# A change to a kernel

A Trainium2 kernel in raw Bass. Each change is traced through the code before it is run; then its result is given, and at the end why.

## The inputs

From the reference program:

~~~python
kernel_name = 'mk_decoder_preln_d1_seqx_r4_d9ed11'
~~~

The reference program's inputs, by name, type and shape:

~~~text
x: float32 [64, 128, 256]
ctx_1024: float32 [64, 128, 256]
L0_attn_qkv_w: float32 [256, 768]
L0_attn_qkv_b: float32 [768]
L0_attn_rq_w: float32 [256, 64]
L0_attn_rq_b: float32 [64]
L0_attn_rkv_w: float32 [256, 128]
L0_attn_rkv_b: float32 [128]
L0_attn_rout_w: float32 [64, 256]
L0_attn_rout_b: float32 [256]
L0_attn_out_w: float32 [256, 256]
L0_attn_out_b: float32 [256]
L0_attn_gl_w: float32 [16, 1]
L0_attn_gr_w: float32 [16, 1]
L0_xattn_Wq: float32 [256, 256]
L0_xattn_bq: float32 [256]
L0_xattn_Wk: float32 [256, 256]
L0_xattn_bk: float32 [256]
L0_xattn_Wv: float32 [256, 256]
L0_xattn_bv: float32 [256]
L0_xattn_gamma: float32 [256]
L0_xattn_beta: float32 [256]
L0_ffn_slot_init: float32 [64, 256]
L0_ffn_slot_scale: float32 [64, 1]
L0_ffn_w1: float32 [128, 512]
L0_ffn_b1: float32 [128]
L0_ffn_w2: float32 [64, 128]
L0_ffn_b2: float32 [64]
L0_ffn_gru_wih: float32 [768, 256]
L0_ffn_gru_whh: float32 [768, 256]
L0_ffn_gru_bih: float32 [768]
L0_ffn_gru_bhh: float32 [768]
L0_ffn_wv: float32 [256, 256]
L0_ffn_bv: float32 [256]
L0_ffn_wo: float32 [256, 256]
L0_ffn_bo: float32 [256]
L0_ffn_tau: float32 [1]
~~~

## The kernel

This version passes the check below. Parts that the changes do not touch are left out, as marked.

~~~python
from contextlib import ExitStack
import concourse.bass as bass
from concourse import mybir
F32 = mybir.dt.float32
BF16 = mybir.dt.bfloat16
ALU = mybir.AluOpType
ACT = mybir.ActivationFunctionType
AX = mybir.AxisListType
B, S, D = 64, 128, 256
C = D // 128
H, HD = 16, 16
LH, LAT = 4, S // 2
# ... lines 13 to 16 left out
PT = 2 * S
# ... lines 18 to 21 left out
SLOTS, TOPK = 64, 8
# ... lines 23 to 28 left out
class At:
    def __init__(self, i, off, by=2):
        self.i, self.off, self.by = i, off, by
    @property
    def row(self):
# ... lines 34 to 37 left out
    def back(self, k=1):
        return At(self.i, self.off - k, self.by)
# ... lines 40 to 45 left out
    def count(self, per, k):
        return self.i * (self.by * per) + (self.off * per + k)
    def turn(self, per, k):
        return self.i * (self.by // 2 * per) + (self.off // 2 * per + k)
def wait(eng, sem, value):
    if isinstance(value, int) and value <= 0:
        return
    eng.wait_ge(sem, value)
# ... lines 54 to 61 left out
def decoder(nc, a, out):
    with ExitStack() as ctx:
        def sem(name):
            return ctx.enter_context(nc.semaphore(name))
        def sb(name, shape, dt=F32):
            return ctx.enter_context(nc.sbuf_tensor(name, shape, dt))
        score_banks = ctx.enter_context(nc.psum_tensor("score_banks", [128, 4, 512], F32))
        bank = [score_banks[:, b, :] for b in range(4)]
        bank += [ctx.enter_context(nc.psum_tensor(f"bank{b}", [128, 512], F32)) for b in range(4, 8)]
        x_sb = sb("x_sb", [128, B, D])
        ident = sb("ident", [128, 128])
        ident_bf = sb("ident_bf", [128, 128], BF16)
        with ExitStack() as kept:
            cross = CrossWeights(nc, kept)
            with ExitStack() as scope:
                attentions(nc, scope, sem, a, bank, x_sb, ident, ident_bf, cross)
            slot_weights = SlotWeights(nc, kept, sem, a)
# ... lines 79 to 85 stand in the diff
            return scope.enter_context(nc.sbuf_tensor(name, shape, dt))
        G = 3 * D
        self.w1 = sb("w1", [128, 2 * C, 128])
        self.b1 = sb("b1", [128, 1])
        self.w2 = sb("w2", [128, SLOTS])
        self.b2 = sb("b2", [128, SLOTS])
# ... lines 92 to 99 left out
        self.b_o = sb("b_o", [128, D])
        self.slot_init = sb("slot_init", [128, D])
        self.slot_scale = sb("slot_scale", [128, 1])
        self.loaded = sem("f_weights_loaded")
# ... lines 104 to 109 left out
    def load(self, sp):
# ... lines 111 to 114 left out
        for k in range(2):
            half = slice(SLOTS * k, SLOTS * k + SLOTS)
            for tile, src in self.slot:
                sp.dma_start(tile[half, :], src).then_inc(self.loaded, 16)
class CrossWeights:
    def __init__(self, nc, scope):
        def sb(name, shape, dt=F32):
            return scope.enter_context(nc.sbuf_tensor(name, shape, dt))
# ... lines 123 to 135 left out
def attentions(nc, scope, sem, a, bank, x_sb, ident, ident_bf, cross):
    def sb(name, shape, dt=F32):
        return scope.enter_context(nc.sbuf_tensor(name, shape, dt))
# ... lines 139 to 163 left out
    xn = sb("xn", [128, 2, D])
# ... lines 165 to 204 left out
    x_bias = sb("x_bias", [128, 2, D])
# ... lines 206 to 208 left out
    pool_turn, sp_turn = sem("pool_turn"), sem("sp_turn")
    loaded, gate_loaded, cross_loaded = sem("weights_loaded"), sem("gate_weights_loaded"), sem("cross_weights_loaded")
    cross_made = sem("cross_consts_made")
    made, made_v = sem("consts_made_pool"), sem("consts_made_dve")
    def by_head(x):
        return x.rearrange("p (h n) -> p h n", n=HD + 1)
    with nc.Block() as block:
# ... lines 216 to 232 left out
        def _(sp):
            sp.dma_start(x_sb[:, 0:4, :], a["x"].rearrange("s p d -> p s d")[:, 0:4, :]).then_inc(loaded, 16)
# ... lines 235 to 248 left out
        def _(dve):
# ... lines 250 to 263 left out
            for w, g, products in terms:
                n = w.shape[1]
                nc.vector.tensor_tensor(products.rearrange("p c (h n) -> p c h n", n=HD), w[:, :, :, 0:HD],
                                        g[:].unsqueeze(1).unsqueeze(1).to_broadcast([128, n, H, HD]),
                                        ALU.mult).then_inc(made_v, 1)
            nc.vector.tensor_tensor(tmp[1][:, 1, :].rearrange("p (h n) -> p h n", n=HD),
                                    w_rout[:, 0:D].rearrange("p (h n) -> p h n", n=HD),
                                    gate_r[:].unsqueeze(1).to_broadcast([128, H, HD]), ALU.mult).then_inc(made_v, 1)
# ... lines 272 to 289 left out
            nc.vector.tensor_tensor(cross.b_k[:], cross.b_qk[:, 2:4].unsqueeze(1).to_broadcast([128, 2, 2]),
                                    cross.row_half[:].unsqueeze(2).to_broadcast([128, 2, 2]),
                                    ALU.mult).then_inc(cross_made, 1)
# ... lines 293 to 296 left out
        def _(pool):
# ... lines 298 to 315 left out
            nc.gpsimd.tensor_copy(ident_bf[:], ident[:]).then_inc(made, 1)
# ... lines 317 to 319 left out
    attn_phase(nc, sem, locals(), local=True)
def attn_phase(nc, sem, t, local):
    ph = 0 if local else 1
    P = "ab"[ph]
    a, bank, x_sb, ident, ident_bf = t["a"], t["bank"], t["x_sb"], t["ident"], t["ident_bf"]
    var_eps, minus_half, eps, pool_turn, sp_turn = (
# ... lines 326 to 328 left out
    (ctx_in, stats, moments, rstd, xn, xn_t, ctx_t, qk_f, qk_rest, qk_part, lat_f, lat_raw, lat_rest, lat_part) = (
        t[k] for k in ("ctx_in", "stats", "moments", "rstd", "xn", "xn_t", "ctx_t", "qk_f", "qk_rest", "qk_part",
                       "lat_f", "lat_raw", "lat_rest", "lat_part"))
# ... lines 332 to 337 left out
    (tmp, z_local, z_remote, gate_z, gate_t, gate, mix_t, x_bias, q_tok, lat_rows) = (
        t[k] for k in ("tmp", "z_local", "z_remote", "gate_z", "gate_t", "gate", "mix_t", "x_bias", "q_tok", "lat_rows"))
# ... lines 340 to 342 left out
    tr_bank, proj_bank, score_bank, av_bank, back_bank, out_bank = (
# ... lines 344 to 349 left out
    def s(name):
        return None if name in (only_context if local else only_local) else sem(f"{P}_{name}")
# ... lines 352 to 377 left out
    out_filled, xb_ready, x_done = s("out_filled"), s("xb_ready"), s("x_done")
# ... lines 379 to 386 left out
    with nc.Block() as block:
        @block.sync
        def _(sp):
            def load(at):
# ... lines 391 to 396 left out
                sp.dma_start(dst, source[:, bass.ds(at.row, 2), :]).then_inc(x_loaded[at.par], 16)
# ... lines 398 to 400 left out
            def step(at):
                p = at.par
                wait(sp, av_filled, at.count(GROUPS, -GROUPS))
                if at.off >= 2:
                    sp.sem_inc(sp_turn, 1)
# ... lines 406 to 409 left out
                for what, part in order:
                    if what != "lat" and part == 0:
                        wait(sp, q_ready if what == "q" else k_ready, at.count(1, 1))
# ... lines 413 to 444 left out
        def _(pe):
# ... lines 446 to 487 left out
            def project_lat(at):
                pe.wait_ge(q_ready, at.count(1, 1))
                project(proj_bank[0][:, 0:PT], lambda c: w_lat[:, c, :], xn_t).then_inc(lat_filled, 1)
# ... lines 491 to 599 left out
            def back(at, tt):
                pe.wait_ge(av_ready, at.count(2, tt + 1))
                if tt == 1:
                    pe.wait_ge(attn_ready, at.count(2, 1))
                elif local:
                    wait(pe, mixT_ready, at.count(1, 0))
                else:
                    qT = 2 if at.off + 1 < NPAIR or not isinstance(at.i, int) else 1
                    pe.wait_ge(qT_ready, at.count(1, qT))
                for g in range(4):
                    mm = pe.transpose(back_bank[:, 128 * g:128 * g + 128], av_t[tt][:, g, :], ident[:])
                mm.then_inc(back_filled, 1)
# ... lines 612 to 620 left out
            def project_out(at):
# ... lines 622 to 627 left out
                mm.then_inc(out_filled, 1)
# ... lines 629 to 669 left out
        def _(act):
            def copy_xn(at):
                act.wait_ge(xnT_filled, at.count(1, 1))
                wait(act, v_filled if local else q_filled, at.count(2 if local else 1, 0))
                nc.scalar.activation(xn_t[:].rearrange("p c t -> p (c t)"), tr_bank[:],
                                     ACT.Copy).then_inc(xnT_ready, 1)
            def copy_ctx(at):
                act.wait_ge(ctxT_filled, at.count(1, 1))
                wait(act, v_filled, at.count(2, 0))
                nc.scalar.activation(ctx_t.rearrange("p c t -> p (c t)"), out_bank[:],
                                     ACT.Copy).then_inc(ctxT_ready, 1)
            def step(at):
                prev, old, following = at.back(), at.back(2), at.back(-1)
                def copy_lat_t(tt):
                    act.wait_ge(lpT_filled, prev.count(2, tt + 1))
                    wait(act, lo_filled, prev.count(1, 0))
                    nc.scalar.activation(lat_pt[tt][:].rearrange("p h t -> p (h t)"), (tr_bank, out_bank)[tt][:],
                                         ACT.Copy).then_inc(lpT_ready, 1)
# ... lines 688 to 743 left out
                def exp(g):
# ... lines 745 to 1007 left out
        def _(pool):
# ... lines 1009 to 1017 left out
            def mask_weights(at, g):
                pool.wait_ge(exp_done, at.count(GROUPS, g + 1))
                pool.sem_inc(pool_turn, 1)
# ... lines 1021 to 1025 left out
            def bias_x(at):
                wait(pool, x_done, at.count(1, 0))
                nc.gpsimd.tensor_tensor(x_bias[:], x_pair(at), b_out[:].unsqueeze(1).to_broadcast([128, 2, D]),
                                        ALU.add).then_inc(xb_ready, 1)
# ... lines 1030 to 1034 left out
            def mix(at):
                pool.wait_ge(mix_step, at.count(2, 1))
                pool.wait_ge(gate_ready, at.count(1, 1))
                nc.gpsimd.tensor_tensor(heads(tmp[0]), heads(tmp[2]),
                                        gate[:].rearrange("p t h -> p (t h)").unsqueeze(2)
                                        .to_broadcast([128, 2 * H, HD]), ALU.mult).then_inc(mix_step, 1)
# ... lines 1041 to 1050 left out
            def scale_normed(at):
                pool.wait_ge(norm_ready, at.count(1, 1))
                nc.gpsimd.tensor_tensor(tmp[2][:], tmp[1][:], gamma[:].unsqueeze(1).to_broadcast([128, 2, D]),
                                        ALU.mult).then_inc(mix_step, 1)
# ... lines 1055 to 1059 left out
            def lat_weights(at):
                pool.wait_ge(lsum_step, at.count(3, 3))
                wait(pool, lpT_filled, at.count(2, 0))
                nc.gpsimd.tensor_tensor(
# ... lines 1064 to 1066 left out
                    .to_broadcast([128, 2 * LH, LAT, 2]), ALU.mult).then_inc(lp_ready, 1)
# ... lines 1068 to 1095 left out
def cross_attention(nc, scope, sem, a, score_banks, bank, x_sb, ident, ident_bf, cross, slot_weights):
    def sb(name, shape, dt=F32):
        return scope.enter_context(nc.sbuf_tensor("c_" + name, shape, dt))
    def s(name):
        return sem("c_" + name)
# ... lines 1101 to 1109 left out
    xn = sb("xn", [128, 2, D])
# ... lines 1111 to 1145 left out
    shift_step, x_done, pool_turn = s("shift_step"), s("x_done"), s("pool_turn")
# ... lines 1147 to 1150 left out
    with nc.Block() as block:
        @block.sync
        def _(sp):
            def load(at):
                wait(sp, ctxT_filled, at.count(1, -1))
                wait(sp, ctx_loaded[at.par], at.turn(16, 0))
                sp.dma_start(ctx_in[at.par][:], source[:, bass.ds(at.row, 2), :]).then_inc(ctx_loaded[at.par], 16)
# ... lines 1158 to 1164 left out
            sp.wait_ge(slot_weights.loaded, slot_weights.all_loaded)
# ... lines 1166 to 1268 left out
            def back(at, tt):
                pe.wait_ge(av_ready, at.count(2, tt + 1))
                if tt == 0:
                    pe.wait_ge(qT_ready, at.count(1, 2 if more(at) else 1))
                else:
                    pe.wait_ge(attn_ready, at.count(2, 1))
                for g in range(4):
                    mm = pe.transpose(back_bank[:, 128 * g:128 * g + 128], av_t[tt][:, g, :], ident[:])
                mm.then_inc(back_filled, 1)
# ... lines 1278 to 1313 left out
        def _(act):
            def copy_xn(at):
                act.wait_ge(xnT_filled, at.count(1, 1))
                wait(act, q_filled, at.count(1, 0))
                nc.scalar.activation(xn_t[:].rearrange("p c t -> p (c t)"), xT_bank[:],
                                     ACT.Copy).then_inc(xnT_ready, 1)
            def copy_ctx(at):
                act.wait_ge(ctxT_filled, at.count(1, 1))
                wait(act, v_filled, at.count(1, 0))
                nc.scalar.activation(ctx_t[:].rearrange("p c t -> p (c t)"), ctxT_bank[:],
                                     ACT.Copy).then_inc(ctxT_ready, 1)
            def evac_k(at):
                act.wait_ge(k_filled, at.count(1, 1))
                wait(act, sct_filled, at.count(2, -2))
                for half in range(2):
                    for e in range(2):
                        ins = nc.scalar.activation(k_z[at.par][half][:, e, :], k_bank[:, e * PT:e * PT + PT], ACT.Relu,
                                                   bias=cross.b_k[:, half, e:e + 1],
                                                   scale=cross.row_half[:, half:half + 1])
# ... lines 1333 to 1353 left out
            def copy_max(at, tt):
                act.wait_ge(maxT_filled, at.count(2, tt + 1))
                wait(act, sct_filled, at.count(2, tt - 1))
                nc.scalar.activation(max_t[:, tt, :], maxT_bank[:].bitcast(BF16)[:, 0:128],
                                     ACT.Copy).then_inc(maxT_ready, 1)
            def exp(at, tt):
                act.wait_ge(sct_filled, at.count(2, tt + 1))
                wait(act, av_filled, at.count(2, tt - 1))
                for g in range(4):
                    nc.scalar.activation(probs_t[tt][:, 4 * g:4 * g + 4, :].rearrange("p j q -> p (j q)"),
                                         score_banks[:, g, :], ACT.Exp, scale=SCALE).then_inc(exp_done, 1)
            def evac_av(at, tt):
                act.wait_ge(av_filled, at.count(2, tt + 1))
                wait(act, back_filled, at.count(2, tt - 1))
                nc.scalar.activation(av_t[tt][:].rearrange("p g t -> p (g t)"), av_bank[:],
                                     ACT.Copy).then_inc(av_ready, 1)
# ... lines 1370 to 1396 left out
        def _(dve):
# ... lines 1398 to 1431 left out
            def bias_v(at):
                dve.wait_ge(v_filled, at.count(1, 1))
                wait(dve, v_relu, at.count(1, 0))
                nc.vector.tensor_tensor(v_raw[:], v_bank[:].rearrange("p (t d) -> p t d", t=2),
                                        cross.b_v[:].unsqueeze(1).to_broadcast([128, 2, D]), ALU.add).then_inc(v_ready, 1)
            def normalise(at, tt):
# ... lines 1438 to 1441 left out
                nc.vector.reciprocal(inv[:, tt, :], sums[:, tt, :]).then_inc(sum_step, 1)
                dve.wait_ge(sum_step, at.count(4, 2 * tt + 2))
                wait(dve, sum_ready, at.count(1, 0))
                nc.vector.tensor_tensor(attn[:, tt, :].rearrange("p (h n) -> p h n", n=HD), src[:, :, 0:HD],
                                        inv[:, tt, :].unsqueeze(2).to_broadcast([128, H, HD]),
                                        ALU.mult).then_inc(attn_ready, 1)
# ... lines 1448 to 1501 left out
        def _(pool):
# ... lines 1503 to 1513 left out
            def mask_weights(at, tt):
                for g in range(4):
                    pool.wait_ge(exp_done, at.count(8, 4 * tt + g + 1))
                    pool.sem_inc(pool_turn, 1)
# ... lines 1518 to 1525 left out
            def scale_normed(at):
                pool.wait_ge(norm_ready, at.count(1, 1))
                nc.gpsimd.tensor_tensor(scaled[:], normed[:], cross.gamma[:].unsqueeze(1).to_broadcast([128, 2, D]),
                                        ALU.mult).then_inc(shift_step, 1)
# ... lines 1530 to 1545 left out
                    out_deviation(old)
                if second.real:
                    x_deviation(second)
# ... lines 1549 to 1555 stand in the diff
    PS = 2 * SLOTS
    NOT_CHOSEN = -3e38
    tau_abs = sb("tau_abs", [128, 1])
    inv_tau = sb("inv_tau", [128, 1])
    bv_cols = sb("bv_cols", [128, C, 128])
    slot0 = sb("slot0", [128, D])
    slot0_t = sb("slot0_t", [128, C, PS])
    mean_w = sb("mean_w", [SLOTS, 1])
    slot_mean = sb("slot_mean", [128, C])
    b1_all = sb("b1_all", [128, 1])
    h_gates = sb("h_gates", [128, G])
    rz_const = sb("rz_const", [128, 2 * D])
# ... lines 1568 to 1574 stand in the diff
    rstd = sb("f_rstd", [128, 2])
    minus_half = sb("f_minus_half", [128, 2])
    eps = sb("f_eps", [128, 2])
    XW = D + 1
    xn_all = sb("f_xn", [128, 4, 2, XW])
    xn = [xn_all[:, i, :, :] for i in range(4)]
    xn_t = sb("f_xn_t", [128, C, PT])
    h_t = sb("h_t", [128, PT])
    logits = sb("logits", [128, 2, SLOTS])
    top = sb("top", [128, 2, TOPK])
    rest = sb("rest", [128, 2, SLOTS])
    neg_top = sb("neg_top", [128, 2])
    expd = sb("expd", [128, 2, SLOTS])
# ... lines 1588 to 1596 stand in the diff
    gi_t = sb("gi_t", [128, C, PS])
    rz = sb("rz", [128, 2 * D])
    rz_t = sb("rz_t", [128, 2 * D])
# ... lines 1600 to 1602 left out
    n_out = sb("n_out", [128, D])
    h_n = sb("h_n", [128, D])
    z_hn = sb("z_hn", [128, D])
# ... lines 1606 to 1612 stand in the diff
        @block.vector
        def _(dve):
# ... lines 1615 to 1631 stand in the diff
            dve.wait_ge(prep_p, 2)
            nc.vector.tensor_copy(slot_mean[:], bank[1][:, 0:C]).then_inc(prep_v, 1)
            dve.wait_ge(prep_p, 3)
            nc.vector.tensor_tensor(b1_all[:], bank[2][:, 0:1], w.b1[:], ALU.add).then_inc(prep_v, 1)
# ... lines 1636 to 1653 stand in the diff
            for c in range(C):
# ... lines 1655 to 1661 stand in the diff
            for lo, hi, b in ((0, 512, 3), (512, G, 4)):
                for c in range(C):
                    mm = pe.matmul(bank[b][:, 0:hi - lo], slot0_t[:, c, :], w.w_hh[:, c, lo:hi], start=(c == 0), stop=(c == C - 1))
            mm.then_inc(prep_p, 1)
            for d in range(C):
                for c in range(C):
                    pe.matmul(bank[5][:, D * d:D * d + D], w.wv[:, c, 128 * d:128 * d + 128], w.wo[:, c, :],
                              start=(c == 0), stop=(c == C - 1), skip_group_check=True)
# ... lines 1670 to 1689 stand in the diff
    LAST = 4
    with nc.Block() as block:
        @block.sync
        def _(sp):
            def step(at):
                give = at.back(4)
                if give.real:
                    sp.wait_ge(y_ready, give.count(1, 1))
                    sp.dma_start(dest[:, bass.ds(give.row, 2), :], y[give.par][:]).then_inc(stored[give.par], 16)
            pairs(sp, step, LAST, by=BY)
            for k in range(2):
                sp.wait_ge(stored[k], 16 * (NPAIR // 2))
        @block.tensor
        def _(pe):
# ... lines 1704 to 1712 stand in the diff
                pe.wait_ge(hid_ready, at.count(1, 1))
                wait(pe, logit_ready, at.count(1, 0))
                for tt in range(2):
                    mm = pe.matmul(logit_bank[:, SLOTS * tt:SLOTS * tt + SLOTS], h_t[:, S * tt:S * tt + S], w.w2[:],
                                   start=True, stop=True, skip_group_check=True)
                mm.then_inc(logit_filled, 1)
            def transpose_x(at):
                pe.wait_ge(xn_ready, at.count(1, 1))
                wait(pe, xnT_ready, at.count(1, 0))
                for tt in range(2):
                    for c in range(C):
                        mm = pe.transpose(tr_bank[:, c * PT + tt * S:c * PT + tt * S + S],
                                          xn[at.off % BY][:, tt, 128 * c:128 * c + 128], ident[:])
                mm.then_inc(xnT_filled, 1)
# ... lines 1727 to 1732 stand in the diff
            def transpose_slots(at):
                pe.wait_ge(slot_ready, at.count(1, 1))
                wait(pe, val_ready, at.count(1, 0))
                for c in range(C):
                    mm = pe.transpose(new_bank[:, PS * c:PS * c + PS], slot_new[:, 128 * c:128 * c + 128], ident[:])
                mm.then_inc(newT_filled, 1)
            def slot_values(at):
                pe.wait_ge(newT_ready, at.count(1, 1))
# ... lines 1741 to 1756 stand in the diff
                for lo, hi, b in ((0, 2 * D, 0), (2 * D, G, 1)):
                    for c in range(C):
                        mm = pe.matmul(gate_bank[b][:, 0:hi - lo], gi_t[:, c, :], w.w_ih[:, c, lo:hi],
                                       start=(c == 0), stop=(c == C - 1))
# ... lines 1761 to 1776 stand in the diff
        @block.scalar
        def _(act):
            def copy_xn(at):
                act.wait_ge(xnT_filled, at.count(1, 1))
                wait(act, hid_filled, at.count(1, 0))
                nc.scalar.activation(xn_t[:].rearrange("p c t -> p (c t)"), tr_bank[:], ACT.Copy).then_inc(xnT_ready, 1)
            def copy_slots(at):
                act.wait_ge(newT_filled, at.count(1, 1))
                wait(act, val_filled, at.count(1, 0))
                nc.scalar.activation(slot_new_t[:].rearrange("p c n -> p (c n)"), new_bank[:, 0:C * PS],
                                     ACT.Copy).then_inc(newT_ready, 1)
            def gelu(at):
                act.wait_ge(hid_filled, at.count(1, 1))
# ... lines 1790 to 1799 stand in the diff
                nc.scalar.activation(gi_t[:].rearrange("p c n -> p (c n)"), in_bank[:, 0:C * PS],
                                     ACT.Copy).then_inc(giT_ready, 1)
            def exp(at):
                act.wait_ge(negtop_ready, at.count(1, 1))
                wait(act, alpha_ready, at.count(2, 0))
                for tt in range(2):
                    ins = nc.scalar.activation(expd[:, tt, :], logits[:, tt, :], ACT.Exp, bias=neg_top[:, tt:tt + 1])
                ins.then_inc(exp_ready, 1)
            def gates(at):
                act.wait_ge(rz_ready, at.count(1, 1))
                wait(act, slot_ready, at.count(1, 0))
                nc.scalar.activation(rz_t[:], rz[:], ACT.Tanh, scale=0.5).then_inc(rz_tanh, 1)
            def candidate(at):
                act.wait_ge(n_in_ready, at.count(1, 1))
# ... lines 1814 to 1821 stand in the diff
        @block.vector
        def _(dve):
            def x_rows(at, tt):
                return x_sb[:, bass.ds(at.row + tt, 1), :].rearrange("p s d -> p (s d)")
# ... lines 1826 to 1833 left out
            def norm_scale(at):
                dve.wait_ge(ln_scaled, at.count(1, 1))
                wait(dve, in_filled, at.count(1, 1 - BY))
                for tt in range(2):
                    ins = nc.vector.tensor_scalar(xn[at.off % BY][:, tt, 0:D], x_rows(at, tt), moments[:, tt, 0:1],
                                                  rstd[:, tt:tt + 1], ALU.subtract, ALU.mult)
                ins.then_inc(xn_ready, 1)
# ... lines 1841 to 1859 stand in the diff
                for tt in range(2):
                    ins = nc.vector.max(top[:, tt, :], logits[:, tt, :])
# ... lines 1862 to 1868 stand in the diff
            def route_weights(at):
                dve.wait_ge(pick_step, at.count(4, 1))
                dve.wait_ge(exp_ready, at.count(1, 1))
                for tt in range(2):
                    ins = nc.vector.scalar_tensor_tensor(chosen[:, tt, :], rest[:, tt, :], NOT_CHOSEN, expd[:, tt, :],
                                                         ALU.is_le, ALU.mult)
                ins.then_inc(pick_step, 1)
                dve.wait_ge(pick_step, at.count(4, 2))
                nc.vector.tensor_reduce(chosen_sum[:], chosen[:], AX.X, ALU.add).then_inc(pick_step, 1)
# ... lines 1878 to 1886 stand in the diff
                wait(dve, rz_tanh, at.count(1, 0))
# ... lines 1888 to 1897 stand in the diff
                nc.vector.tensor_tensor(n_in[:], gate_bank[1][:, 0:D], r_hn_c[:], ALU.add).then_inc(n_in_ready, 1)
            def new_slots(at):
                dve.wait_ge(hn_ready, at.count(1, 1))
                nc.vector.scalar_tensor_tensor(z_hn[:], rz_t[:, D:2 * D], 1.0, h_n[:], ALU.add,
                                               ALU.mult).then_inc(zhn_ready, 1)
                dve.wait_ge(zhn_ready, at.count(1, 1))
                wait(dve, newT_filled, at.count(1, 0))
                nc.vector.scalar_tensor_tensor(slot_new[:], z_hn[:], 0.5, n_out[:], ALU.mult,
                                               ALU.add).then_inc(slot_ready, 1)
            def step(at):
                following, second = at.back(-1), at.back(-2)
                norms = at.real and following.real
                routed, fed, updated, given = (at.back(k) for k in (1, 2, 3, 4))
# ... lines 1911 to 1944 stand in the diff
            norm_scale(At(0, 0))
            dve.wait_ge(ln_step, 2)
            norm_stats(At(0, 1))
            pairs(dve, step, LAST, ahead=1, by=BY)
        @block.gpsimd
        def _(pool):
# ... lines 1951 to 1955 left out
            def reset_gate(at):
                pool.wait_ge(rz_tanh, at.count(1, 1))
                nc.gpsimd.tensor_tensor(r_hn[:], rz_t[:, 0:D], half_hn[:], ALU.mult).then_inc(rhn_step, 1)
                pool.wait_ge(rhn_step, at.count(1, 1))
                wait(pool, n_in_ready, at.count(1, 0))
                nc.gpsimd.tensor_tensor(r_hn_c[:], r_hn[:], n_const[:], ALU.add).then_inc(rhn_ready, 1)
            def old_less_candidate(at):
# ... lines 1963 to 1981 stand in the diff
    import numpy as np
    import concourse.bacc as bacc
    from concourse import mybir as mb
    from concourse.bass_utils import run_bass_kernel_spmd
    given = {k: np.asarray(v) for k, v in inputs.items()}
    def attn(name):
        return given["L0_attn_" + name]
    def xattn(name):
        return given["L0_xattn_" + name]
    def ffn(name):
        return given["L0_ffn_" + name]
# ... lines 1993 to 2036 left out
~~~

## The check

Each version is built for the chip and then run in the instruction-level simulator with its race detector on. The run must end, and the outputs must be finite and agree with the reference within bounds. A version can fail by a data race, a semaphore race, a deadlock, NaN or inf, wrong values, a read of memory that it has not written, or a refusal by the build. The simulator fills memory that was never written with NaN and refuses most reads of bytes that still belong to an earlier tile. The race detector takes semaphore waits and drains, with what follows from them, as order. Queue order serves between TensorE's matmuls and transposes, except in the row-tile case below; on another engine it does not order a compute instruction's write after an earlier compute instruction's read, whatever the distance. It also counts as data races, when nothing orders them, two engines on one PSUM bank and 32-partition quadrant, reads included; two matmuls from different row tiles of one tiling mode into one bank and quadrant; and two Pool instructions in which different Q7 cores both read or both write the same 16 partitions, the cores being counted from each operand's start partition. A wait on an engine's compute instruction covers its earlier compute instructions. Most reads of SBUF or PSUM bytes last written under another tensor's name are refused, padding included.

## Change 1, to the kernel above

~~~diff
--- before.py
+++ after.py
@@ -79,7 +79,7 @@
             with ExitStack() as scope:
                 cross_attention(nc, scope, sem, a, score_banks, bank, x_sb, ident, ident_bf, cross, slot_weights)
             with ExitStack() as scope:
-                slots(nc, scope, sem, a, out, bank, x_sb, ident, slot_weights)
+                slots(nc, scope, sem, a, out, score_banks, bank, x_sb, ident, slot_weights)
 class SlotWeights:
     def __init__(self, nc, scope, sem, a):
         def sb(name, shape, dt=F32):
@@ -1549,7 +1549,7 @@
             x_deviation(At(0, 0))
             x_deviation(At(0, 1))
             pairs(pool, step, TAIL, ahead=1)
-def slots(nc, scope, sem, a, out, bank, x_sb, ident, w):
+def slots(nc, scope, sem, a, out, score_banks, bank, x_sb, ident, w):
     def sb(name, shape, dt=F32):
         return scope.enter_context(nc.sbuf_tensor(name, shape, dt))
     G = 3 * D
@@ -1568,7 +1568,7 @@
     half_hn = sb("half_hn", [128, D])
     n_const = sb("n_const", [128, D])
     w_vo = sb("w_vo", [128, C, D])
-    b_vo = sb("b_vo", [128, D])
+    b_all = sb("b_all", [128, D])
     stats = sb("f_stats", [128, 2, 6])
     moments = sb("f_moments", [128, 2, 2])
     var_eps = sb("f_var_eps", [128, 2])
@@ -1588,9 +1588,8 @@
     chosen = sb("chosen", [128, 2, SLOTS])
     chosen_sum = sb("chosen_sum", [128, 2])
     chosen_inv = sb("chosen_inv", [128, 2])
-    alpha_all = sb("alpha", [128, 2, 2, PS])
-    alpha = [alpha_all[:, i, :, :] for i in range(2)]
-    alpha_t = [sb(f"alpha_t{i}", [128, 2, 128]) for i in range(4)]
+    alpha = [sb(f"alpha{i}", [128, 2, SLOTS]) for i in range(2)]
+    alpha_t = [sb(f"alpha_t{i}", [128, 128]) for i in range(4)]
     w_sum = sb("w_sum", [128, 1])
     w_inv = sb("w_inv", [128, 1])
     gi = sb("gi", [128, D])
@@ -1606,7 +1605,6 @@
     slot_new = sb("slot_new", [128, D])
     slot_new_t = sb("slot_new_t", [128, C, PS])
     slot_val = sb("slot_val", [128, D])
-    x_bias = sb("f_x_bias", [128, 2, D])
     y = [sb(f"y{i}", [128, 2, D]) for i in range(2)]
     prep_v, prep_p = sem("f_prep_dve"), sem("f_prep_pe")
     with nc.Block() as block:
@@ -1615,17 +1613,16 @@
             nc.vector.memset(minus_half[:], -0.5)
             nc.vector.memset(eps[:], LN_EPS)
             nc.vector.memset(mean_w[:], 1.0 / SLOTS).then_inc(prep_v, 1)
-            nc.vector.memset(alpha_all[:], 0.0).then_inc(prep_v, 1)
             nc.vector.memset(xn_all[:, :, :, D:XW], 1.0).then_inc(prep_v, 1)
             dve.wait_ge(w.loaded, w.all_loaded)
             nc.vector.tensor_scalar(slot0[:], w.slot_init[:], w.slot_scale[:, 0:1], None, ALU.mult).then_inc(prep_v, 1)
             nc.vector.tensor_copy(bv_cols[:], w.bv[:].unsqueeze(2).to_broadcast([128, C, 128])).then_inc(prep_v, 1)
             nc.vector.scalar_tensor_tensor(tau_abs[:], w.tau[:], -1.0, w.tau[:], ALU.mult, ALU.max).then_inc(prep_v, 1)
+            dve.wait_ge(prep_v, 5)
+            nc.vector.tensor_scalar(tau_abs[:], tau_abs[:], 0.1, None, ALU.add).then_inc(prep_v, 1)
             dve.wait_ge(prep_v, 6)
-            nc.vector.tensor_scalar(tau_abs[:], tau_abs[:], 0.1, None, ALU.add).then_inc(prep_v, 1)
+            nc.vector.reciprocal(inv_tau[:], tau_abs[:]).then_inc(prep_v, 1)
             dve.wait_ge(prep_v, 7)
-            nc.vector.reciprocal(inv_tau[:], tau_abs[:]).then_inc(prep_v, 1)
-            dve.wait_ge(prep_v, 8)
             nc.vector.tensor_scalar(w.b2[:], w.b2[:], inv_tau[:, 0:1], None, ALU.mult).then_inc(prep_v, 1)
             dve.wait_ge(prep_p, 1)
             nc.vector.tensor_copy(slot0_t[:].rearrange("p c n -> p (c n)"), bank[0][:, 0:C * PS]).then_inc(prep_v, 1)
@@ -1636,18 +1633,18 @@
             dve.wait_ge(prep_p, 4)
             nc.vector.tensor_tensor(h_gates[:, 0:512], bank[3][:], w.b_hh[:, 0:512], ALU.add).then_inc(prep_v, 1)
             nc.vector.tensor_tensor(h_gates[:, 512:G], bank[4][:, 0:G - 512], w.b_hh[:, 512:G], ALU.add).then_inc(prep_v, 1)
-            dve.wait_ge(prep_v, 14)
+            dve.wait_ge(prep_v, 13)
             nc.vector.tensor_tensor(rz_const[:], h_gates[:, 0:2 * D], w.b_ih[:, 0:2 * D], ALU.add).then_inc(prep_v, 1)
             nc.vector.tensor_scalar(half_hn[:], h_gates[:, 2 * D:G], 0.5, None, ALU.mult).then_inc(prep_v, 1)
-            dve.wait_ge(prep_v, 16)
+            dve.wait_ge(prep_v, 15)
             nc.vector.tensor_tensor(n_const[:], half_hn[:], w.b_ih[:, 2 * D:G], ALU.add).then_inc(prep_v, 1)
             dve.wait_ge(prep_p, 5)
             nc.vector.tensor_copy(w_vo[:].rearrange("p c n -> p (c n)"), bank[5][:, 0:C * D]).then_inc(prep_v, 1)
-            nc.vector.tensor_copy(b_vo[:], bank[6][:, 0:D]).then_inc(prep_v, 1)
-            dve.wait_ge(prep_v, 19)
+            nc.vector.tensor_tensor(b_all[:], bank[6][:, 0:D], w.b_o[:], ALU.add).then_inc(prep_v, 1)
+            dve.wait_ge(prep_v, 18)
         @block.tensor
         def _(pe):
-            pe.wait_ge(prep_v, 4)
+            pe.wait_ge(prep_v, 3)
             for c in range(C):
                 mm = pe.transpose(bank[0][:, PS * c:PS * c + PS], slot0[:, 128 * c:128 * c + 128], ident[:])
             mm.then_inc(prep_p, 1)
@@ -1655,7 +1652,7 @@
                 mm = pe.matmul(bank[1][:, c:c + 1], slot0[0:SLOTS, 128 * c:128 * c + 128], mean_w[:],
                                start=True, stop=True, skip_group_check=True)
             mm.then_inc(prep_p, 1)
-            pe.wait_ge(prep_v, 11)
+            pe.wait_ge(prep_v, 10)
             for c in range(C):
                 mm = pe.matmul(bank[2][:, 0:1], w.w1[:, C + c, :], slot_mean[:, c:c + 1], start=(c == 0), stop=(c == C - 1))
             mm.then_inc(prep_p, 1)
@@ -1670,20 +1667,23 @@
             for c in range(C):
                 mm = pe.matmul(bank[6][:, 0:D], bv_cols[:, c, :], w.wo[:, c, :], start=(c == 0), stop=(c == C - 1))
             mm.then_inc(prep_p, 1)
-    tr_bank, hid_bank, logit_bank, in_bank, gate_bank, new_bank, out_bank = (
-        bank[0], bank[1], bank[2], bank[3], bank[4:6], bank[6], bank[7])
+    tr_bank, hid_bank, out_bank, gate_bank, new_bank, in_bank = (
+        bank[0], bank[1], bank[2:4], bank[4:6], bank[6], bank[7])
+    logit_bank = hid_bank[:, PT:PT + 2 * SLOTS]
     def s(name):
         return sem(f"f_{name}")
     ln_eps, ln_scaled = s("ln_eps"), s("ln_scaled")
     ln_step, xn_ready, xnT_filled, xnT_ready = s("ln_step"), s("xn_ready"), s("xnT_filled"), s("xnT_ready")
     hid_filled, hid_ready, logit_filled, logit_ready = s("hid_filled"), s("hid_ready"), s("logit_filled"), s("logit_ready")
     top_ready, negtop_ready, exp_ready = s("top_ready"), s("negtop_ready"), s("exp_ready")
-    pick_step, alpha_ready, alphaT_filled, alphaT_ready = s("pick_step"), s("alpha_ready"), s("alphaT_filled"), s("alphaT_ready")
+    pick_step, alpha_ready, alphaT_ready = s("pick_step"), s("alpha_ready"), s("alphaT_ready")
     in_filled, in_step, giT_filled, giT_ready = s("in_filled"), s("in_step"), s("giT_filled"), s("giT_ready")
     gate_filled, rz_ready, rz_tanh, rhn_step, rhn_ready = s("gate_filled"), s("rz_ready"), s("rz_tanh"), s("rhn_step"), s("rhn_ready")
+    gi_ready = s("gi_ready")
     n_in_ready, n_ready, hn_ready, zhn_ready, slot_ready = s("n_in_ready"), s("n_ready"), s("hn_ready"), s("zhn_ready"), s("slot_ready")
     newT_filled, newT_ready, val_filled, val_ready = s("newT_filled"), s("newT_ready"), s("val_filled"), s("val_ready")
-    out_filled, xb_ready, y_ready = s("out_filled"), s("xb_ready"), s("y_ready")
+    out_filled, y_ready, dve_turn = s("out_filled"), s("y_ready"), s("dve_turn")
+    pool_turn = s("pool_turn")
     stored = [s(f"stored{i}") for i in range(2)]
     dest = out.rearrange("s p d -> p s d")
     BY = 4
@@ -1704,9 +1704,10 @@
             def slot_inputs(at):
                 pe.wait_ge(alpha_ready, at.count(2, 2))
                 wait(pe, giT_ready, at.count(1, 0))
+                wait(pe, alphaT_ready, at.count(1, 0))
                 for tt in range(2):
                     half = slice(SLOTS * tt, SLOTS * tt + SLOTS)
-                    mm = pe.matmul(in_bank[half, 0:XW], alpha[at.par][:, tt, half], xn[at.off % BY][:, tt, :],
+                    mm = pe.matmul(in_bank[half, 0:XW], alpha[at.par][:, tt, :], xn[at.off % BY][:, tt, :],
                                    start=True, stop=True, skip_group_check=True)
                 mm.then_inc(in_filled, 1)
             def route(at):
@@ -1727,6 +1728,7 @@
             def hidden(at):
                 pe.wait_ge(xnT_ready, at.count(1, 1))
                 wait(pe, hid_ready, at.count(1, 0))
+                wait(pe, logit_ready, at.count(1, 0))
                 for c in range(C):
                     mm = pe.matmul(hid_bank[:, 0:PT], w.w1[:, c, :], xn_t[:, c, :], start=(c == 0), stop=(c == C - 1))
                 mm.then_inc(hid_filled, 1)
@@ -1741,16 +1743,12 @@
                 for c in range(C):
                     mm = pe.matmul(new_bank[:, 0:D], slot_new_t[:, c, :], w_vo[:, c, :], start=(c == 0), stop=(c == C - 1))
                 mm.then_inc(val_filled, 1)
-            def transpose_alpha(at):
-                wait(pe, y_ready, at.count(1, -2))
-                for tt in range(2):
-                    mm = pe.transpose(out_bank[:, 128 * tt:128 * tt + 128], alpha[at.par][:, tt, :], ident[:])
-                mm.then_inc(alphaT_filled, 1)
             def transpose_inputs(at):
-                pe.wait_ge(in_step, at.count(3, 3))
+                pe.wait_ge(gi_ready, at.count(1, 1))
                 for c in range(C):
-                    mm = pe.transpose(in_bank[:, PS * c:PS * c + PS], gi[:, 128 * c:128 * c + 128], ident[:])
-                mm.then_inc(giT_filled, 1)
+                    pe.transpose(in_bank[:, PS * c:PS * c + PS], gi[:, 128 * c:128 * c + 128], ident[:])
+                pe.transpose(in_bank[:, 2 * PS:3 * PS], alpha[at.par][:].rearrange("p t n -> p (t n)"),
+                             ident[:]).then_inc(giT_filled, 1)
             def gates(at):
                 pe.wait_ge(giT_ready, at.count(1, 1))
                 wait(pe, n_in_ready, at.count(1, 0))
@@ -1761,16 +1759,16 @@
                 mm.then_inc(gate_filled, 1)
             def give_out(at):
                 pe.wait_ge(val_ready, at.count(1, 1))
-                later = 3 if at.back(-2).real else 2 if at.back(-1).real else 1
-                pe.wait_ge(alphaT_ready, at.count(1, later))
-                for tt in range(2):
-                    mm = pe.matmul(out_bank[:, D * tt:D * tt + D], alpha_t[at.off % BY][:, tt, :], slot_val[:],
+                pe.wait_ge(alphaT_ready, at.count(1, 1))
+                wait(pe, y_ready, at.count(1, 0))
+                for tt in range(2):
+                    half = slice(SLOTS * tt, SLOTS * tt + SLOTS)
+                    mm = pe.matmul(out_bank[tt][:, 0:D], alpha_t[at.off % BY][half, :], slot_val[half, :],
                                    start=True, stop=True, skip_group_check=True)
                 mm.then_inc(out_filled, 1)
             def step(at):
-                for back, what in ((2, slot_inputs), (1, route), (0, transpose_x), (4, transpose_slots),
-                                   (2, transpose_alpha), (2, transpose_inputs), (0, hidden), (4, slot_values),
-                                   (2, gates), (4, give_out)):
+                for back, what in ((1, route), (0, transpose_x), (2, slot_inputs), (4, transpose_slots), (0, hidden),
+                                   (2, transpose_inputs), (4, slot_values), (2, gates), (4, give_out)):
                     if at.back(back).real:
                         what(at.back(back))
             pairs(pe, step, LAST, by=BY)
@@ -1790,10 +1788,14 @@
                 wait(act, logit_filled, at.count(1, 0))
                 nc.scalar.activation(h_t[:], hid_bank[:, 0:PT], ACT.Gelu, bias=b1_all[:, 0:1]).then_inc(hid_ready, 1)
             def copy_alpha(at):
-                act.wait_ge(alphaT_filled, at.count(1, 1))
+                act.wait_ge(giT_filled, at.count(1, 1))
                 wait(act, out_filled, at.count(1, 1 - BY))
-                nc.scalar.activation(alpha_t[at.off % BY][:].rearrange("p t n -> p (t n)"), out_bank[:, 0:256],
+                nc.scalar.activation(alpha_t[at.off % BY][:], in_bank[:, 2 * PS:3 * PS],
                                      ACT.Copy).then_inc(alphaT_ready, 1)
+            def scale_inputs(at):
+                act.wait_ge(in_step, at.count(2, 2))
+                wait(act, giT_filled, at.count(1, 0))
+                nc.scalar.activation(gi[:], in_bank[:, 0:D], ACT.Copy, scale=w_inv[:, 0:1]).then_inc(gi_ready, 1)
             def copy_inputs(at):
                 act.wait_ge(giT_filled, at.count(1, 1))
                 wait(act, gate_filled, at.count(1, 0))
@@ -1814,8 +1816,8 @@
                 wait(act, slot_ready, at.count(1, 0))
                 nc.scalar.activation(n_out[:], n_in[:], ACT.Tanh).then_inc(n_ready, 1)
             def step(at):
-                for back, what in ((3, gates), (0, copy_xn), (4, copy_slots), (2, copy_alpha),
-                                   (2, copy_inputs), (3, candidate), (1, exp), (0, gelu)):
+                for back, what in ((3, gates), (0, copy_xn), (4, copy_slots), (2, scale_inputs), (3, candidate),
+                                   (2, copy_inputs), (2, copy_alpha), (1, exp), (0, gelu)):
                     if at.back(back).real:
                         what(at.back(back))
             pairs(act, step, LAST, by=BY)
@@ -1841,19 +1843,17 @@
             def mean_inputs(at):
                 dve.wait_ge(in_filled, at.count(1, 1))
                 nc.vector.tensor_scalar(w_sum[:], in_bank[:, D:XW], 1e-8, None, ALU.add).then_inc(in_step, 1)
-                dve.wait_ge(in_step, at.count(3, 1))
+                dve.wait_ge(in_step, at.count(2, 1))
+                wait(dve, gi_ready, at.count(1, 0))
                 nc.vector.reciprocal(w_inv[:], w_sum[:]).then_inc(in_step, 1)
-                dve.wait_ge(in_step, at.count(3, 2))
-                wait(dve, giT_filled, at.count(1, 0))
-                nc.vector.tensor_scalar(gi[:], in_bank[:, 0:D], w_inv[:, 0:1], None, ALU.mult).then_inc(in_step, 1)
             def slot_values(at):
                 dve.wait_ge(val_filled, at.count(1, 1))
                 wait(dve, out_filled, at.count(1, 0))
-                nc.vector.tensor_tensor(slot_val[:], new_bank[:, 0:D], b_vo[:], ALU.add).then_inc(val_ready, 1)
+                nc.vector.tensor_tensor(slot_val[:], new_bank[:, 0:D], b_all[:], ALU.add).then_inc(val_ready, 1)
             def route_logits(at):
                 dve.wait_ge(logit_filled, at.count(1, 1))
                 wait(dve, exp_ready, at.count(1, 0))
-                nc.vector.scalar_tensor_tensor(logits[:], logit_bank[:, 0:2 * SLOTS].rearrange("p (t n) -> p t n", t=2),
+                nc.vector.scalar_tensor_tensor(logits[:], logit_bank.rearrange("p (t n) -> p t n", t=2),
                                                inv_tau[:, 0:1], w.b2[:].unsqueeze(1).to_broadcast([128, 2, SLOTS]),
                                                ALU.mult, ALU.add).then_inc(logit_ready, 1)
             def route_top(at):
@@ -1862,7 +1862,7 @@
                 ins.then_inc(top_ready, 1)
             def route_mark(at):
                 dve.wait_ge(top_ready, at.count(1, 1))
-                nc.vector.tensor_scalar(neg_top[:], top[:, :, 0], -1.0, None, ALU.mult).then_inc(negtop_ready, 1)
+                dve.sem_inc(dve_turn, 1)
                 for tt in range(2):
                     ins = nc.vector.match_replace(rest[:, tt, :], top[:, tt, :], logits[:, tt, :], NOT_CHOSEN)
                 ins.then_inc(pick_step, 1)
@@ -1878,9 +1878,9 @@
                 dve.wait_ge(pick_step, at.count(4, 3))
                 nc.vector.reciprocal(chosen_inv[:], chosen_sum[:]).then_inc(pick_step, 1)
                 dve.wait_ge(pick_step, at.count(4, 4))
-                wait(dve, alphaT_filled, at.count(1, -1))
-                for tt in range(2):
-                    nc.vector.tensor_scalar(alpha[at.par][:, tt, SLOTS * tt:SLOTS * tt + SLOTS], chosen[:, tt, :],
+                wait(dve, giT_filled, at.count(1, -1))
+                for tt in range(2):
+                    nc.vector.tensor_scalar(alpha[at.par][:, tt, :], chosen[:, tt, :],
                                             chosen_inv[:, tt:tt + 1], None, ALU.mult).then_inc(alpha_ready, 1)
             def gates(at):
                 dve.wait_ge(gate_filled, at.count(1, 1))
@@ -1888,10 +1888,9 @@
                 nc.vector.tensor_tensor(rz[:], gate_bank[0][:], rz_const[:], ALU.add).then_inc(rz_ready, 1)
             def output(at):
                 dve.wait_ge(out_filled, at.count(1, 1))
-                dve.wait_ge(xb_ready, at.count(1, 1))
                 wait(dve, stored[at.par], at.turn(16, 0))
-                nc.vector.tensor_tensor(y[at.par][:], out_bank[:].rearrange("p (t d) -> p t d", t=2), x_bias[:],
-                                        ALU.add).then_inc(y_ready, 1)
+                nc.vector.tensor_tensor(y[at.par][:], score_banks[:, 2:4, 0:D],
+                                        x_sb[:, bass.ds(at.row, 2), :], ALU.add).then_inc(y_ready, 1)
             def candidate(at):
                 dve.wait_ge(rhn_ready, at.count(1, 1))
                 wait(dve, n_ready, at.count(1, 0))
@@ -1911,34 +1910,33 @@
                 if norms:
                     dve.wait_ge(ln_step, following.count(2, 1))
                     dve.wait_ge(xn_ready, at.count(1, 1))
-                if fed.real:
-                    mean_inputs(fed)
+                if updated.real:
+                    gates(updated)
                 if routed.real:
                     route_logits(routed)
                 if norms:
                     norm_moments()
+                if routed.real:
+                    dve.wait_ge(logit_ready, routed.count(1, 1))
+                    dve.sem_inc(dve_turn, 1)
+                    route_top(routed)
+                if fed.real:
+                    mean_inputs(fed)
+                if routed.real:
+                    route_mark(routed)
                 if updated.real:
                     candidate(updated)
-                if routed.real:
-                    dve.wait_ge(logit_ready, routed.count(1, 1))
                 if at.real and second.real:
                     dve.wait_ge(ln_step, following.count(2, 2))
                     norm_stats(second)
-                if routed.real:
-                    route_top(routed)
-                    route_mark(routed)
-                if given.real:
-                    slot_values(given)
                 if norms:
                     norm_scale(following)
                 if updated.real:
                     new_slots(updated)
+                if given.real:
+                    slot_values(given)
                 if routed.real:
                     route_weights(routed)
-                if fed.real:
-                    gates(fed)
-                if given.real:
-                    output(given)
             norm_stats(At(0, 0))
             dve.wait_ge(ln_step, 1)
             norm_moments()
@@ -1963,19 +1961,20 @@
                 pool.wait_ge(n_ready, at.count(1, 1))
                 wait(pool, zhn_ready, at.count(1, 0))
                 nc.gpsimd.tensor_tensor(h_n[:], slot0[:], n_out[:], ALU.subtract).then_inc(hn_ready, 1)
-            def bias_x(at):
-                wait(pool, y_ready, at.count(1, 0))
-                nc.gpsimd.tensor_tensor(x_bias[:], x_sb[:, bass.ds(at.row, 2), :],
-                                        w.b_o[:].unsqueeze(1).to_broadcast([128, 2, D]), ALU.add).then_inc(xb_ready, 1)
+            def negate_top(at):
+                pool.wait_ge(top_ready, at.count(1, 1))
+                wait(pool, exp_ready, at.count(1, 0))
+                pool.sem_inc(pool_turn, 1)
+                nc.gpsimd.tensor_scalar(neg_top[:], top[:, :, 0], -1.0, None, ALU.mult).then_inc(negtop_ready, 1)
             def step(at):
                 if at.back(3).real:
                     reset_gate(at.back(3))
+                if at.back(1).real:
+                    negate_top(at.back(1))
                 if at.real and not at.last:
                     one_over_deviation(At(at.i, at.off + 1, at.by))
                 if at.back(3).real:
                     old_less_candidate(at.back(3))
-                if at.back(4).real:
-                    bias_x(at.back(4))
             one_over_deviation(At(0, 0))
             pairs(pool, step, LAST, ahead=1, by=BY)
 def kernel(**inputs):
~~~

### Trace

1. Hunks in order.
 - The `slots` call and signature gain `score_banks`.
 - `b_vo` becomes `b_all`.
 - `alpha` becomes two `[128,2,64]` tiles and `alpha_t` four `[128,128]` tiles.
 - `f_x_bias` goes, and so does the alpha memset, so `prep_v` thresholds drop by one.
 - `b_all` takes bank 6 plus `w.b_o`.
 - Banks are remapped: tr 0, hid and logits 1, out 2 and 3, gates 4 and 5, new 6, in 7.
 - Semaphores: `alphaT_filled` and `xb_ready` go; `gi_ready`, `dve_turn` and `pool_turn` come.
 - PE: new waits in `slot_inputs` and `hidden`; `transpose_alpha` folds into `transpose_inputs`; `give_out` takes half rows into two banks; the step is reordered.
 - ACT: `copy_alpha` reads bank 7, `scale_inputs` is new, the step is reordered.
 - DVE: `mean_inputs` has two increments; `route_mark` loses `neg_top`; the alpha writes are dense; `output` reads `score_banks` and `x_sb`; the step list is rewritten.
 - Pool: `bias_x` is replaced by `negate_top`.

2. Prep counts. Increments on `prep_v` are: mean_w 1, xn_all 2, slot0 3, bv_cols 4, tau_abs 5, plus 0.1 at 6, inv_tau 7, b2 8, slot0_t 9, slot_mean 10, b1_all 11, h_gates 12 and 13, rz_const 14, half_hn 15, n_const 16, w_vo 17, b_all 18. The waits are 5, 6, 7, 13, 15 and 18, with PE at 3 and 10. Each sits on the producer it needs. `bv_cols` (4) lies under PE's wait for 10. These agree.

3. Is bank 1 now contended? `route(t)` writes columns 256 to 383 after `hid_ready` t+1, so gelu(t) has read. `hidden(t+1)` waits `logit_ready` at t+1, so DVE has read the logits. gelu(t+1) needs `hid_filled` t+2, which is behind that. No two engines meet in bank 1.

4. Is bank 7 contended? For pair 0, `slot_inputs` fills columns 0 to 256 and gives `in_filled` 1. DVE reads column 256 and gives `in_step` 1; the reciprocal gives 2. ACT `scale_inputs` waits `in_step` 2, reads the bank and gives `gi_ready` 1. PE transposes after `gi_ready` 1 and gives `giT_filled` 1. ACT copies inputs and alpha, giving `giT_ready` 1 and `alphaT_ready` 1. `slot_inputs` of pair 1 waits for both at 1. It is one chain throughout. The transposes write columns 0 to 383, inside 512.
 `gi` is rewritten only after `giT_filled`, by `wait(act, giT_filled, at.count(1, 0))`. `w_inv` is rewritten after `gi_ready`. `w_sum` of pair 1 follows `in_filled` 2, which descends from `in_step` 2.

5. Is a dense alpha right? `alpha[par]` as lhsT `[128 tokens, 64]` goes to partitions 0 to 63 or 64 to 127. Its transpose puts tt's slots on rows 64·tt onwards, and `give_out` uses `alpha_t[half]` against `slot_val[half]`. K is 64 on both sides. The two row tiles write bank 2 and bank 3, so the row-tile rule of the Trainium skill's PSUM page is kept. Every alpha byte is written by `route_weights` before a read, so the lost memset leaves no unwritten bytes. Rewriting alpha waits `giT_filled` at t−1, covering pair t−2, the last user of that parity.

6. `negate_top`: Pool reads `top` after `top_ready` and writes `neg_top` after `exp_ready` of the earlier pair. Does DVE overwrite `top` too early? `route_weights(t)` waits `exp_ready` t+1, and ACT's exp waited `negtop_ready` t+1, so the next `route_top` is behind Pool's read. The operands are SBUF, legal for Pool. `dve_turn` and `pool_turn` are only incremented in the printed lines.

7. DVE `gates(updated)` now runs at the head of the step for t−3. PE `gates` of that pair ran a step earlier, giving `gate_filled`. ACT `gates` for t−3 waits `rz_ready`, then Pool `reset_gate`, then DVE `candidate(updated)` later in the same step. This ordering has no cycle.

8. Who calls `output`? The old DVE step ended with `if given.real:` and `output(given)`; both lines are removed. The new step reads in full: waits, `gates(updated)`, `route_logits`, `norm_moments`, `route_top`, `mean_inputs`, `route_mark`, `candidate`, `norm_stats(second)`, `norm_scale`, `new_slots`, `slot_values(given)`, `route_weights(routed)`. Then follows `norm_stats(At(0, 0))`, the code after the function. Is a call hidden elsewhere? The lines of the step ahead of the hunk are printed: `def step`, `following, second`, `norms`, `routed, fed, updated, given`. The lines after are printed too, down to `pairs(dve, step, LAST, ahead=1, by=BY)`. The hunk header promises 33 new lines, and 33 are there. `output` is defined and edited but never called.

9. What hangs on it? `output` holds the only `.then_inc(y_ready, 1)`. The sync engine, at its first real give, pair 0, does `sp.wait_ge(y_ready, give.count(1, 1))`, needing 1. The value stays 0. No store is issued, so `stored[k]` stays 0 and the closing `sp.wait_ge(stored[k], 16 * (NPAIR // 2))` is also out of reach.

10. PE on pair 0: `wait(pe, y_ready, at.count(1, 0))` is a wait for 0 and is skipped, so `out_filled` reaches 1. For pair 1 the wait is for `y_ready` 1, and PE stops there. DVE then runs short of `in_filled`, `logit_filled` and the like, ACT starves and Pool follows. Every engine stalls in the last block.

11. Could something fail before that stall? Up to pair 1's `give_out`, `slot_val` of pair 1 waits `out_filled` 1 and is met. Rewriting `alpha_t` waits `out_filled` for pair t−4, in order. `slot_new` waits `newT_filled`. No unordered access was found there. Banks 2 and 3 are touched only by PE, since DVE never reads them.

12. Weighing: the rewired banks and operands close on their waits. The dropped `output(given)` leaves `y_ready` at 0 on every schedule, with SP blocked at pair 0 and PE at pair 1. The forecast is a hang in the slots block.

Verdict before the run: it deadlocks (chance of passing: 2 in 100).

### Result

The version deadlocked.

~~~text
DeadlockException: Deadlock detected!
simulate(): machine quiescent with 13 timeline(s) still parked — deadlock:
  The program has branches, so an instruction said to be still to come may never run.
  Core 0: PE is stuck at I-8036 (Matmult, kernel.py:1766): f_y_ready (Sem248) is 0 and must be >= 1. Nothing found on this core adds to it.
  Core 0: SP is stuck at I-7807 (DMACopy, kernel.py:1698): f_y_ready (Sem248) is 0 and must be >= 1. Nothing found on this core adds to it.
  Core 0: DVE is stuck at I-9022 (EventSemaphore, just before kernel.py:1856): f_logit_filled (Sem220) is 5 and must be >= 6. PE I-8041 (Matmult, kernel.py:1717) would add 1, but comes 4 instructions after I-8036, where PE is stuck; 6 more instructions would add to it.
  Core 0: PL is stuck at I-9839 (EventSemaphore, just before kernel.py:1968): f_top_ready (Sem222) is 5 and must be >= 6. DVE I-9029 (Max, kernel.py:1861) would add 1, but comes 6 instructions after I-9022, where DVE is stuck; 10 more instructions would add to it.
  Core 0: ACT is stuck at I-8519 (EventSemaphore, just before kernel.py:1780): f_xnT_filled (Sem216) is 6 and must be >= 7. PE I-8047 (Matmult, kernel.py:1725) would add 1, but comes 9 instructions after I-8036, where PE is stuck; 5 more instructions would add to it.
~~~

## Trying a fix

Steps 8 to 10 found it: f_y_ready (Sem248) is 0, "Nothing found on this core adds to it", and PE and SP are parked on it; DVE, PL and ACT wait behind PE. The repair restores the lost `output(given)` call, last in DVE's `step`, after `slot_values(given)`.

~~~diff
--- before.py
+++ after.py
@@ -1938,4 +1938,6 @@
                 if routed.real:
                     route_weights(routed)
+                if given.real:
+                    output(given)
             norm_stats(At(0, 0))
             dve.wait_ge(ln_step, 1)
~~~

Each pair now adds 1 to `y_ready`, which SP and PE's next `give_out` count. At the end of the step DVE has already supplied `val_ready`, `gi_ready` and `n_in_ready` that PE needs to reach `give_out`, so no cycle appears. Banks 2 and 3 are read after `out_filled` and rewritten after `y_ready`. The risk is a race or value fault that the hang hid, in left-out lines or in the reordered loop; none shows in the printed waits. Chance of passing: 88 in 100.

The patched version passed the check.

The run confirms that the restored call ends the hang within all the check's bounds; the patched version was not run on a chip. The patch cures the fault and keeps the change, but DVE still waits for `out_filled` at the end of each step whose `given` is real, before its next step. After `slot_values(given)`, ahead of `route_weights(routed)`, is another place, untested. The forecast's "DVE has already supplied `val_ready`, `gi_ready`" errs: ACT's `scale_inputs` increments `gi_ready`.

## Why change 1 failed

The rule comes from the code: a wait whose semaphore has no increment to reach its count never passes. Before the change, `output(given)` at the end of the DVE `step` gave one `y_ready` for each pair, so both SP's store and PE's next use of the output bank could go on.

A chip would hang too: the semaphore has no increment in the program, and the Trainium skill's page "Debugging Trainium Hangs" names unsatisfiable semaphore waits as a cause.

The trace in hindsight. The forecast of the trace was right. Step 8 decided it, by going through the whole new DVE `step` and finding no `output`; its count of 33 new lines recounts correctly. Steps 9 and 10 give the stall points that the message reports, and the `prep_v` increments of step 2 recount to 18.

The failing run settles the hang only. The patched version, which passed, shows that the rewired banks and operands of steps 3 to 5 hold under the check once the call is back. Steps 9 to 11 lean in part on left-out lines: the definitions of `pairs` and `At.real`, and for the search in step 11 also the bodies of `norm_stats`, `norm_moments` and `one_over_deviation`. The sentence of step 11 on banks 2 and 3 holds for the last block only: in the block before it DVE reads bank 2 for `b1_all` and bank 3 for `h_gates`.

To carry over. When a change rewrites a step list and its offsets, check which stage functions are no longer called, and that each semaphore still waited on, by any engine, has increments that can run and reach the count.
